# A change to a kernel

A Trainium2 kernel in raw Bass. Each change is traced through the code before it is run; then its result is given, and at the end why.

## The inputs

The reference program's inputs, by name, type and shape:

~~~text
x: float32 [128, 64, 128]
ctx_1024: float32 [128, 64, 128]
itok_BxS_0_4095: int32 [128, 64]
itok_BxS_0_511: int32 [128, 64]
L0_xattn_Wq: float32 [128, 128]
L0_xattn_bq: float32 [128]
L0_xattn_Wk: float32 [128, 128]
L0_xattn_bk: float32 [128]
L0_xattn_Wv: float32 [128, 128]
L0_xattn_bv: float32 [128]
L0_xattn_Wo: float32 [128, 128]
L0_xattn_bo: float32 [128]
L0_ffn_w1: float32 [512, 128]
L0_ffn_b1: float32 [512]
L0_ffn_w2: float32 [128, 512]
L0_ffn_b2: float32 [128]
L1_xattn_Wq: float32 [128, 128]
L1_xattn_bq: float32 [128]
L1_xattn_Wk: float32 [128, 128]
L1_xattn_bk: float32 [128]
L1_xattn_Wv: float32 [128, 128]
L1_xattn_bv: float32 [128]
L1_xattn_Wo: float32 [128, 128]
L1_xattn_bo: float32 [128]
L1_ffn_sim_matrix: float32 [128, 16]
L1_ffn_gates: float32 [16]
L1_ffn_q_proj: float32 [16, 128, 128]
L1_ffn_k_proj: float32 [16, 128, 128]
L1_ffn_v_proj: float32 [16, 128, 128]
L1_ffn_o_proj: float32 [16, 128, 128]
L2_xattn_Wq: float32 [128, 128]
L2_xattn_Wkv: float32 [16, 128]
L2_xattn_Wc: float32 [128, 128]
L2_ffn_attn_nw: float32 [128]
L2_ffn_attn_nb: float32 [128]
L2_ffn_wg: float32 [128, 8]
L2_ffn_inter_w: float32 [8, 128, 512]
L2_ffn_inter_b: float32 [8, 512]
L2_ffn_output_w: float32 [8, 512, 128]
L2_ffn_output_b: float32 [8, 128]
L2_ffn_res_inter_w: float32 [128, 512]
L2_ffn_res_inter_b: float32 [512]
L2_ffn_res_output_w: float32 [512, 128]
L2_ffn_res_output_b: float32 [128]
L2_ffn_res_coef: float32 [128, 2]
L3_xattn_kv_pos_ids: int32 [64]
L3_xattn_Wq: float32 [128, 128]
L3_xattn_Wkv: float32 [128, 256]
L3_xattn_Wo: float32 [128, 128]
L3_ffn_W_in: float32 [128, 512]
L3_ffn_b_in: float32 [512]
L3_ffn_W_out: float32 [512, 128]
L3_ffn_b_out: float32 [128]
~~~

## The kernel

This version passes the check below. Parts that the changes do not touch are left out, as marked.

~~~python
from contextlib import ExitStack
from collections import namedtuple
import concourse.bass as bass
import numpy as np
from concourse import mybir
ALU = mybir.AluOpType
ACT = mybir.ActivationFunctionType
AX_X = mybir.AxisListType.X
F32 = mybir.dt.float32
BF16 = mybir.dt.bfloat16
I32 = mybir.dt.int32
P = 128
D = 128
S = 64
H = 16
HD = D // H
TG = 4
GT = TG * P
SG = GT // S
LANES = 2
# ... lines 21 to 32 left out
class Chain:
    def __init__(self, eng, sem, i=None, per=0):
        self.eng, self.sem, self.i, self.per, self.n = eng, sem, i, per, 0
    def did(self, ins):
        ins.then_inc(self.sem, 1)
        self.n += 1
        return self.n
    def wait(self, n=None):
        n = self.n if n is None else n
        self.eng.wait_ge(self.sem, n if self.i is None else self.per * self.i + n)
    def close(self):
        assert self.i is None or self.per == self.n, f"a round has {self.n} steps, not {self.per}"
def wait(eng, sem, value):
    if not isinstance(value, int) or value > 0:
        eng.wait_ge(sem, value)
def settle(eng, k):
    eng.sem_inc(k.settled, 1)
def pipeline(eng, count, parts, unroll=2, behind=2):
# ... lines 51 to 71 left out
def sems(nc, ctx, phase, names):
    s = namedtuple("Semaphores", names)(*(nc.alloc_semaphore(f"{phase}_{n}") for n in names.split()))
    def give_back():
        nc.clear_and_free_semaphores(list(s))
        nc.all_engine_barrier()
    ctx.callback(give_back)
    return s
# ... lines 79 to 89 left out
        last = dve.tensor_scalar(h[:, j, :], k.x[:, t, :], k.mv[:, t, 0:1], k.rstd[:, bass.ds(t, 1)],
                                 ALU.subtract, ALU.mult)
# ... lines 92 to 103 left out
        last = dve.bn_aggr(k.mvn[:, u, j, :], k.bn6[:, u, j, :])
# ... lines 105 to 123 left out
    chain = Chain(dve, s.stats_chain, g, tiles)
# ... lines 125 to 129 left out
        last = dve.bn_aggr(k.mvn[:, par, j, :], k.bn6[:, par, j, :])
# ... lines 131 to 147 left out
def four_transposes(pe, k, out, src):
    for j in range(TG):
        last = pe.transpose(out[:, P * j:P * j + P], src[:, j, :], k.ident[:, :])
    return last
def phase_start(nc, k):
    with ExitStack() as ctx:
# ... lines 154 to 156 left out
        loaded = (s.x0, s.x1, s.x2, s.x3)
        bn6 = ctx.enter_context(nc.sbuf_tensor("start_bn6", [P, k.NT, 6], F32))
        block = ctx.enter_context(nc.Block())
        @block.sync
        def _(sp):
            x = k.dram["x"].rearrange("(t p) c -> p t c", p=P)
            for n in range(PIECES):
                sp.dma_start(k.x[:, TP * n:TP * n + TP, :], x[:, TP * n:TP * n + TP, :]).then_inc(loaded[n], 16)
            sp.dma_start(k.consts[:, :], k.dram["consts"]).then_inc(s.consts, 16)
        @block.gpsimd
        def _(pool):
            pool.memset(k.pad[:, :], 0.0).then_inc(k.started, 1)
# ... lines 169 to 187 left out
def phase_l0_attention(nc, k):
    d = k.dram
    with ExitStack() as ctx:
        def sb(name, shape, dt=F32):
            return ctx.enter_context(nc.sbuf_tensor(f"l0a_{name}", shape, dt))
# ... lines 193 to 196 left out
        bias = sb("bias", [P, 3 * D])
        rest = sb("rest", [P, 3 * D])
        part = sb("part", [P, 3, 3 * D], BF16)
        rows = sb("rows", [P, 3 * D], BF16)
# ... lines 201 to 218 left out
        block = ctx.enter_context(nc.Block())
        @block.sync
        def _(sp):
            for n, name in enumerate(("L0_xattn_Wq", "L0_xattn_Wk", "L0_xattn_Wv", "L0_xattn_Wo")):
                sp.dma_start(w[:, n, :], d[name]).then_inc(s.weights, 16)
            sp.dma_start(bias[:, :], d["L0_xattn_bqko"]).then_inc(s.weights, 16)
            sp.dma_start(bv[:, :], d["L0_xattn_bv"]).then_inc(s.weights, 16)
            def load(g, m):
                wait(sp, s.v_psum, g - 1)
                wait(sp, s.ctx_loaded, 16 * g)
                sp.dma_start(ctxT[:, m, :], d["ctxT"][:, bass.ds(g * GT, GT)]).then_inc(s.ctx_loaded, 16)
            pipeline(sp, k.NG, [(0, load)])
# ... lines 231 to 326 left out
        def _(pool):
            def copy_mv(g, m):
                pool.wait_ge(s.stats_ready, g + 1)
                settle(pool, k)
                pool.tensor_copy(k.mv[:, bass.ds(TG * g, TG), :], k.mvn[:, 0]).then_inc(s.mv_copied, 1)
            pipeline(pool, k.NG, [(3, copy_mv)])
# ... lines 333 to 398 left out
def phase_l0_ffn(nc, k):
    d = k.dram
    FC = F0 // P
    RING4 = 4
    with ExitStack() as ctx:
        def sb(name, shape, dt=F32):
            return ctx.enter_context(nc.sbuf_tensor(f"l0f_{name}", shape, dt))
        s = sems(nc, ctx, "l0f", "var_ready std_ready rstd_ready weights b1_loaded cleared w_chain w_part w_sum w_ready half_ready rms_var rms_std "
# ... lines 407 to 418 left out
        sx = sb("sx", [P, RING4, 6, TG])
        sh = sb("sh", [P, RING4, 8, TG])
        q = sb("q", [P, 2, TG, D], BF16)
        qT = sb("qT", [P, 2, GT], BF16)
        back = sb("back", [P, 2, P])
        h2 = sb("h2", [P, RING4, TG, F0])
        sq = sb("sq", [P, 2, TG, F0], BF16)
# ... lines 426 to 432 stand in the diff
        back_psum = ps[4][0:TG, GT // 2:GT // 2 + P]
        AMAX, R, STEP, LEVELS, BACK, MEAN, POWER, FACTOR = range(8)
        block = ctx.enter_context(nc.Block())
        @block.sync
        def _(sp):
            for dst, name in ((w1f, "L0_ffn_w1T"), (w2f, "L0_ffn_w2T"), (b2, "L0_ffn_b2")):
                sp.dma_start(dst[:, :], d[name]).then_inc(s.weights, 16)
            sp.wait_ge(s.cleared, 1)
# ... lines 441 to 452 stand in the diff
                pe.wait_ge(s.w_part, n + 1)
                pe.matmul(ps[n][:, 0:1], k.ones[:, 0:P], wsum[:, n:n + 1], start=True, stop=True).then_inc(s.w_sum, 1)
# ... lines 455 to 463 left out
            def up(g, m):
                pe.wait_ge(s.qT_ready, g + 1)
                for j in range(TG):
                    wait(pe, s.gelu_ready, TG * (g - 1) + j + 1)
                    pe.matmul(ps[j], qT[:, m % 2, P * j:P * j + P], w1[:, :], start=True, stop=False, skip_group_check=True)
                    pe.matmul(ps[j], back[:, m % 2, :], b1[:, j, :], start=False, stop=True, skip_group_check=True).then_inc(s.h_psum, 1)
# ... lines 470 to 477 left out
            def down(g, m):
                pe.wait_ge(s.q2T_ready, g + 1)
                wait(pe, s.xn_ready, g)
# ... lines 481 to 523 left out
        def _(pool):
# ... lines 525 to 541 left out
            def copy_mv(g, m):
                pool.wait_ge(s.stats_ready, g + 1)
                settle(pool, k)
                pool.tensor_copy(k.mv[:, bass.ds(TG * g, TG), :], k.mvn[:, 0]).then_inc(s.mv_copied, 1)
# ... lines 546 to 627 left out
def attention_core(nc, k, name, r, softmax_scale, wo_name, mask=None, bo=None):
    assert k.NT % TG == 0
    with ExitStack() as ctx:
        def sb(n, shape, dt=F32):
            return ctx.enter_context(nc.sbuf_tensor(f"{name}_{n}", shape, dt))
# ... lines 633 to 644 left out
        ps = k.psum
        block = ctx.enter_context(nc.Block())
        scores = k.banks[:, 0:4, 0:4 * S].rearrange("p a (b n) -> p a b n", n=S)
        oT_psum, sum_psum = ps[6][:, 0:P], ps[6][:, P:2 * P]
        y_psum = ps[7].rearrange("p (t c) -> p t c", c=D)
        @block.sync
        def _(sp):
            sp.dma_start(wo[:, :], k.dram[wo_name]).then_inc(s.weights, 16)
            sp.dma_start(orow[:, :], k.dram[bo or "zero_row"]).then_inc(s.weights, 16)
        @block.gpsimd
        def _(pool):
# ... lines 656 to 684 left out
            def copy_mv(t, j):
                if j == TG - 1:
                    pool.wait_ge(s.stats_ready, t + 1)
                    settle(pool, k)
                    pool.tensor_copy(k.mv[:, bass.ds(t - TG + 1, TG), :], k.mvn[:, 0]).then_inc(s.mv_copied, TG)
# ... lines 690 to 740 left out
        def _(act):
            def copy_pT(t, j):
                act.wait_ge(s.pT_psum, t + 1)
                wait(act, s.o_psum, t - 1)
                act.copy(pT[:, j % 2].rearrange("p a n -> p (a n)"), k.banks[:, 4:6, :].rearrange("p a n -> p (a n)")).then_inc(s.pT_ready, 1)
            def exp(t, j):
                act.wait_ge(s.centred, t + 1)
                all_heads = prob[:, j % 2].rearrange("p a n -> p (a n)")
                act.activation(all_heads, all_heads, ACT.Exp, scale=softmax_scale).then_inc(s.exp_ready, 1)
            pipeline(act, k.NT, [(2, copy_pT), (1, exp)], unroll=TG)
# ... lines 751 to 790 left out
def residents(nc, k, ctx, name, segments=None):
# ... lines 792 to 796 left out
def store_v2(dve, k, r, g):
    for p in range(2):
        half = slice(64 * p, 64 * p + 64)
        out = r.v2[half, bass.ds(SG * g, SG), :].rearrange("k q (j n) -> k q j n", n=HD)
        psum = k.banks[half, 6:8, :].rearrange("k b (q j n) -> k (b q) j n", j=HD, n=2 * HD)[:, :, :, HD * p:HD * p + HD]
        last = dve.tensor_scalar(out, psum, 0.0, None, ALU.add)
# ... lines 803 to 805 left out
RING = 2 * TG
class AttentionCore:
    def __init__(self, nc, k, ctx, s, name, softmax_scale, bias=None, v_pairs=H // 2):
        def sb(n, shape, dt=F32):
            return ctx.enter_context(nc.sbuf_tensor(f"{name}_{n}", shape, dt))
        self.k, self.s, self.scale, self.bias, self.v_pairs = k, s, softmax_scale, bias, v_pairs
# ... lines 812 to 820 left out
        ps = k.psum
# ... lines 822 to 825 left out
        self.y_psum = ps[5].rearrange("p (t c) -> p t c", c=D)
    def clear_v(self, pool, done):
        pool.memset(self.vbd[:, :, :, :, :].rearrange("p a b c d -> p (a b c d)"), 0.0).then_inc(done, 1)
    def score(self, pe, t, r, mask=None):
# ... lines 830 to 833 left out
        if mask is not None:
            for a in range(2):
                rows = slice(64 * a, 64 * a + 64)
# ... lines 837 to 840 left out
        for a in range(2):
            rows = slice(64 * a, 64 * a + 64)
# ... lines 843 to 909 left out
        chain = Chain(dve, s.stats_chain, tile, 1)
# ... lines 911 to 931 left out
    def copy_mv(self, pool, t, r):
        k, s = self.k, self.s
        if r % TG == TG - 1:
            pool.wait_ge(s.stats_ready, t + 1)
            settle(pool, k)
            pool.tensor_copy(k.mv[:, bass.ds(t - TG + 1, TG), :], k.mvn[:, 0]).then_inc(s.mv_copied, TG)
    def v_slots(self, u, p):
        half = slice(64 * p, 64 * p + 64)
        return self.vbd[half, u].rearrange("k q (a e) (f n) -> k (q a) (e f) n", e=2, f=2)[:, :, 0:4:3, HD * p:HD * p + HD]
def phase_l1_attention(nc, k):
    with ExitStack() as ctx:
        def sb(name, shape, dt=F32):
            return ctx.enter_context(nc.sbuf_tensor(f"l1a_{name}", shape, dt))
        s = sems(nc, ctx, "l1a", CORE_SEMS + "var_ready std_ready rstd_ready bk_ready cleared ctx_loaded hT_psum hT_ready q_psum k_psum v_psum row_psum row_ready")
        orow = sb("orow", [P, D])
        core = AttentionCore(nc, k, ctx, s, "l1a", float(HD) ** -0.5, orow[:, :])
# ... lines 948 to 956 left out
        block = ctx.enter_context(nc.Block())
# ... lines 958 to 971 left out
        def _(pool):
            core.clear_v(pool, s.cleared)
            pool.wait_ge(s.row_ready, 1)
            pipeline(pool, k.NT, [(8, lambda t, r: core.copy_mv(pool, t, r)), (1, lambda t, r: core.add_bias(pool, t, r))],
                     unroll=RING, behind=8)
# ... lines 977 to 1060 left out
    shape = [P, z.shape[1], z.shape[2]]
# ... lines 1062 to 1067 left out
def weave(eng, count, deepest, step, unroll=2, behind=2):
# ... lines 1069 to 1086 left out
        def sb(name, shape, dt=F32):
            return ctx.enter_context(nc.sbuf_tensor(f"l1f_{name}", shape, dt))
# ... lines 1089 to 1116 left out
        ps = k.psum
        h_bank, att_bank, rw_bank, y_bank, q_bank, k_bank, v_bank, out_bank = ps
        block = ctx.enter_context(nc.Block())
# ... lines 1120 to 1137 left out
        def _(pool):
            pipeline(pool, k.NG, [(2, lambda g, m: xb_pool(pool, k, s, g, m)),
                                  (3, lambda g, m: x_copy_pool(pool, k, s, g, m))])
# ... lines 1141 to 1361 left out
                def add(xn):
                    dve.tensor_tensor(xn, k.xb[:, m], y_bank.rearrange("p (t c) -> p t c", c=D), ALU.add).then_inc(s.xn_ready, 1)
# ... lines 1364 to 1383 left out
def phase_l2_attention(nc, k):
    with ExitStack() as ctx:
        def sb(name, shape, dt=F32):
            return ctx.enter_context(nc.sbuf_tensor(f"l2c_{name}", shape, dt))
        s = sems(nc, ctx, "l2a", CORE_SEMS + "var_ready std_ready rstd_ready cleared shift_ready ctx_loaded h_ready hT_psum hT_ready "
                 "q_psum q_copied choice_psum hot_chain hot_ready kvw_ready hotT_psum hotT_ready k_psum v_psum v_copied")
        core = AttentionCore(nc, k, ctx, s, "l2a", float(HD) ** -0.5, v_pairs=2)
# ... lines 1391 to 1409 left out
        block = ctx.enter_context(nc.Block())
# ... lines 1411 to 1413 left out
        def _(sp):
            for dst, name in ((wq, "L2_xattn_WqT"), (wkv, "L2_xattn_WkvT"), (core.wo, "L2_xattn_WcT")):
                sp.dma_start(dst[:, :], k.dram[name]).then_inc(s.weights, 16)
            def load(g, u):
                wait(sp, s.kvw_ready, TG * (g - 1))
                wait(sp, s.ctx_loaded, 16 * g)
                sp.dma_start(ctxT[:, u, :], k.dram["ctxT"][:, bass.ds(g * GT, GT)]).then_inc(s.ctx_loaded, 16)
            pipeline(sp, k.NG, [(0, load)])
        @block.gpsimd
        def _(pool):
            pool.memset(hot[:, :, :].rearrange("p t n -> p (t n)"), 0.0).then_inc(s.cleared, 1)
            core.clear_v(pool, s.cleared)
            def keep_q(at, u):
                pool.wait_ge(s.q_copied, at + TG)
                wait(pool, s.score_psum, at - TG)
                pool.tensor_copy(core.qT[:, u, :], q[:, u, :]).then_inc(s.q_ready, TG)
            pipeline(pool, k.NT, [(16, lambda t, r: core.copy_mv(pool, t, r)), (9, at_group(keep_q))], unroll=RING, behind=8)
# ... lines 1431 to 1515 left out
        def _(dve):
# ... lines 1517 to 1520 left out
            def choose(at, u):
                go = lambda ins: ins.then_inc(s.hot_chain, 1)
                wide = lambda ap: ap.unsqueeze(2).to_broadcast([P, TG, S])
                count = k.count128[:, S:P].unsqueeze(1).to_broadcast([P, TG, S])
# ... lines 1525 to 1534 left out
                for b in range(2):
                    rows = slice(S * b, S * b + S)
# ... lines 1537 to 1542 left out
            def spread_v(at, u):
                dve.wait_ge(s.v_copied, at + TG)
                wait(dve, s.o_psum, at - TG)
                for p in range(2):
                    half = slice(64 * p, 64 * p + 64)
                    slots = core.vbd[half, u].rearrange("k q e (f n) -> k q (e f) n", f=2)[:, :, 0:4:3, HD * p:HD * p + HD]
                    last = dve.tensor_copy(slots, v[half, u].unsqueeze(2).to_broadcast([64, SG, 2, HD]))
                last.then_inc(s.v_ready, TG)
            pipeline(dve, k.NT, [(12, lambda t, r: core.centre(dve, t, r)), (14, lambda t, r: core.normalise(dve, t, r)),
                                 (15, lambda t, r: core.new_x(dve, t, r)), (6, at_group(choose)), (8, at_group(store_v)),
                                 (10, at_group(spread_v))],
                     unroll=RING, behind=8)
# ... lines 1555 to 1558 left out
def l3_projections(nc, k, r):
    NP = k.NT + 1
    with ExitStack() as ctx:
        def sb(name, shape, dt=F32):
            return ctx.enter_context(nc.sbuf_tensor(f"l3p_{name}", shape, dt))
# ... lines 1564 to 1581 left out
        ps = k.psum
        block = ctx.enter_context(nc.Block())
        @block.sync
        def _(sp):
            for dst, name in ((wq, "L3_xattn_Wq2"), (wk, "L3_xattn_Wk2"), (wv, "L3_xattn_Wv"), (posi, "positions"), (segi, "segments")):
                sp.dma_start(dst[:, :], k.dram[name]).then_inc(s.weights, 16)
            def load(g, m):
                wait(sp, s.v_psum, g - 1)
                wait(sp, s.ctx_loaded, 48 * g)
                group = k.dram["ctxT"][:, bass.ds(g * GT, GT)]
                sp.dma_start(ctxT[:, m, :], group).then_inc(s.ctx_loaded, 16)
                for copy in range(2):
                    sp.dma_start(ctx2[:, m, :, copy, :], group.rearrange("c (q n) -> c q n", n=S)).then_inc(s.ctx_loaded, 16)
            pipeline(sp, k.NG, [(0, load)])
        @block.tensor
        def _(pe):
# ... lines 1598 to 1603 left out
            def both(bank, lhsT, w):
# ... lines 1605 to 1649 left out
        def _(dve):
# ... lines 1651 to 1654 left out
            flat = lambda ap: ap.rearrange("p a b -> p (a b)")
# ... lines 1656 to 1713 left out
        block = ctx.enter_context(nc.Block())
        @block.vector
        def _(dve):
            chain = Chain(dve, s.chain)
            chain.wait(chain.did(dve.tensor_tensor(away[:, :, :], k.count64.unsqueeze(1).to_broadcast([P, k.NT, S]),
                                                   r.segments[:, :].unsqueeze(2).to_broadcast([P, k.NT, S]), ALU.subtract)))
            chain.wait(chain.did(dve.tensor_scalar(far[:, :, :], away[:, :, :], float(-LOOKBACK), NEG, ALU.is_lt, ALU.mult)))
            chain.wait(chain.did(dve.tensor_scalar(away[:, :, :], away[:, :, :], 0.0, NEG, ALU.is_gt, ALU.mult)))
            chain.wait(chain.did(dve.tensor_tensor(masks[:, :, :], away[:, :, :], far[:, :, :], ALU.add)))
# ... lines 1723 to 1743 left out
        def sb(name, shape, dt=F32):
            return ctx.enter_context(nc.sbuf_tensor(f"l3f_{name}", shape, dt))
# ... lines 1746 to 1766 left out
        block = ctx.enter_context(nc.Block())
        @block.sync
        def _(sp):
            for dst, name in ((w.in_T, "L3_ffn_W_inT"), (w.wout, "L3_ffn_W_out")):
                sp.dma_start(dst[:, :, :].rearrange("p a b -> p (a b)"), k.dram[name]).then_inc(s.weights, 16)
            for dst, name in ((w.b_in, "L3_ffn_b_in"), (w.b_out, "L3_ffn_b_out")):
                sp.dma_start(dst[:, :], k.dram[name]).then_inc(s.weights, 16)
        @block.tensor
        def _(pe):
            pe.wait_ge(s.win_ready, 1)
            for c in range(FC):
                last = pe.transpose(k.psum[0][:, P * c:P * c + P], w.in_T[:, c, :], k.ident)
            last.then_inc(s.win_psum, 1)
        @block.scalar
        def _(act):
            finish_stats_act(act, k, s)
            act.wait_ge(s.win_psum, 1)
            act.copy(w.win[:, :, :].rearrange("p a b -> p (a b)"), k.psum[0])
        @block.gpsimd
        def _(pool):
            most_of_all(pool, s, w, 0)
# ... lines 1788 to 1822 left out
def l3_ffn_up(nc, k, w):
    FC = F0 // P
    with ExitStack() as ctx:
        def sb(name, shape, dt=F32):
            return ctx.enter_context(nc.sbuf_tensor(f"l3u_{name}", shape, dt))
# ... lines 1828 to 1832 left out
        ps = k.psum
        block = ctx.enter_context(nc.Block())
# ... lines 1835 to 1849 left out
        def _(act):
# ... lines 1851 to 1855 left out
            def gelu(g, m):
                act.wait_ge(s.f_psum, g + 1)
                settle(act, k)
                for c in range(FC):
                    last = act.activation(w.hidden[:, c, bass.ds(GT * g, GT)], ps[4 + c], ACT.Gelu,
                                          bias=w.b_in[:, c:c + 1], scale=w.scale[:, 0, c:c + 1])
# ... lines 1862 to 1864 left out
        def _(pool):
            most_of_all(pool, s, w, 1)
# ... lines 1867 to 1894 left out
def l3_ffn_down(nc, k, w):
    FC = F0 // P
    with ExitStack() as ctx:
        def sb(name, shape, dt=F32):
            return ctx.enter_context(nc.sbuf_tensor(f"l3d_{name}", shape, dt))
        s = sems(nc, ctx, "l3d", "scale_chain f_chain f_ready y_psum xb_ready xn_ready stored")
        f = sb("f", [P, 2, FC, GT])
        ps = k.psum
        out = k.dram["out"].rearrange("(t p) c -> p t c", p=P)
        block = ctx.enter_context(nc.Block())
        @block.gpsimd
        def _(pool):
            def store(g, m):
                pool.wait_ge(s.xn_ready, g + 1)
                wait(pool, s.stored, 16 * g)
                settle(pool, k)
                pool.dma_start(out[:, bass.ds(TG * g, TG), :], k.xn[:, m]).then_inc(s.stored, 16)
            pipeline(pool, k.NG, [(1, lambda g, m: xb_pool(pool, k, s, g, m, w.b_out)), (2, store)])
            pool.wait_ge(s.stored, 16 * k.NG)
        @block.tensor
        def _(pe):
            def down(g, m):
                pe.wait_ge(s.f_ready, g + 1)
                wait(pe, s.xn_ready, g - 1)
                for j in range(TG):
                    for c in range(FC):
                        last = pe.matmul(ps[m][:, D * j:D * j + D], f[:, m, c, P * j:P * j + P], w.wout[:, c, :],
                                         start=(c == 0), stop=(c == FC - 1))
                last.then_inc(s.y_psum, 1)
            pipeline(pe, k.NG, [(0, down)])
        @block.vector
        def _(dve):
            chain = Chain(dve, s.scale_chain)
            activation_scale(dve, chain, w, 1)
            def quantise(g, m):
                chain = Chain(dve, s.f_chain, g, 2)
                wait(dve, s.y_psum, g - 1)
                chain.wait(chain.did(dve.tensor_scalar(f[:, m], w.hidden[:, :, bass.ds(GT * g, GT)], w.most[:, 1:2], ROUND, ALU.mult, ALU.add)))
                chain.wait(chain.did(dve.tensor_scalar(f[:, m], f[:, m], ROUND, A_MOST, ALU.subtract, ALU.min)))
                dve.tensor_scalar(f[:, m], f[:, m], -A_MOST - 1, None, ALU.max).then_inc(s.f_ready, 1)
                chain.close()
            def new_x(g, m):
                dve.wait_ge(s.y_psum, g + 1)
                dve.wait_ge(s.xb_ready, g + 1)
                wait(dve, s.stored, 16 * (g - 1))
                dve.scalar_tensor_tensor(out=k.xn[:, m], in0=ps[m].rearrange("p (t c) -> p t c", c=D), scalar=w.inv[:, 1:2],
                                         in1=k.xb[:, m], op0=ALU.mult, op1=ALU.add).then_inc(s.xn_ready, 1)
            pipeline(dve, k.NG, [(0, quantise), (1, new_x)])
EXPERTS = 8
def phase_l2_ffn(nc, k):
    FC = F0 // P
    with ExitStack() as ctx:
# ... lines 1947 to 1957 stand in the diff
def l2_ffn_gate(nc, k, w):
    FC = F0 // P
    N = EXPERTS + 2
    RING4 = 4
    with ExitStack() as ctx:
        def sb(name, shape, dt=F32):
            return ctx.enter_context(nc.sbuf_tensor(f"l2g_{name}", shape, dt))
        s = sems(nc, ctx, "l2g", "var_ready std_ready rstd_ready weights sets norm_chain norm_var norm_std h_ready aT_psum aT_ready "
                 "logit_psum g_chain shift_ready gate_exp hot_ready run_ready count_psum slot_chain slots_ready sent0 sent1 sent2 sent3 "
                 "f_psum f_ready y_psum xn_ready stats_chain stats_ready mv_copied consts_ready")
        sent = (s.sent0, s.sent1, s.sent2, s.sent3)
        wg = sb("wg", [P, N])
        w1 = sb("w1", [P, FC, P])
        b1 = sb("b1", [P, FC])
        w2 = sb("w2", [P, FC, D])
        b2 = sb("b2", [1, GT])
# ... lines 1974 to 1980 stand in the diff
        work = sb("work", [P, 2, 4, TG])
        coef = sb("coef", [P, RING4, TG, 2])
        hot = sb("hot", [P, 2, TG + 1, EXPERTS], BF16)
        tri = sb("tri", [P, P], BF16)
        ones = sb("ones", [P, P], BF16)
        base = sb("base", [1, TG, EXPERTS], BF16)
        one = sb("one", [P, 6, TG])
        place = sb("place", [P, TG, EXPERTS])
        slot = sb("slot", [P, 2, TG], I32)
        f = sb("f", [P, 2, FC, GT])
        a_bank, logit_bank, y_bank, count_bank = k.psum[0:4]
        up_banks = k.psum[4:8]
        block = ctx.enter_context(nc.Block())
        @block.sync
        def _(sp):
            for dst, name in ((wg, "L2_ffn_wg_coef"), (b1, "L2_ffn_res_inter_b"), (b2, "L2_ffn_res_output_b_x4"),
                              (w.nw, "L2_ffn_attn_nw"), (w.nb, "L2_ffn_attn_nb")):
                sp.dma_start(dst[:, :], k.dram[name]).then_inc(s.weights, 16)
            for dst, name in ((w1, "L2_ffn_res_inter_w"), (w2, "L2_ffn_res_output_w")):
                sp.dma_start(dst[:, :, :].rearrange("p a b -> p (a b)"), k.dram[name]).then_inc(s.weights, 16)
            for n in range(2):
                sp.dma_start(w.sets[:, n, :], k.dram["L2_ffn_expert_sets"][P * n:P * n + P, :]).then_inc(s.sets, 16)
            sp.wait_ge(s.sets, 16 * 2)
        @block.gpsimd
        def _(pool):
# ... lines 2006 to 2008 left out
            def scatter(g, m):
                pool.wait_ge(s.slots_ready, g + 1)
                settle(pool, k)
                for j in range(TG):
                    pool.indirect_dma_start(out=w.sent, out_offset=bass.IndirectOffsetOnAxis(ap=slot[:, m % 2, j:j + 1], axis=0),
                                            in_=h[:, m, j, :], in_offset=None).then_inc(sent[m], 16)
            def copy_mv(g, m):
                pool.wait_ge(s.stats_ready, g + 1)
                settle(pool, k)
                pool.tensor_copy(k.mv[:, bass.ds(TG * g, TG), :], k.mvn[:, m % 2]).then_inc(s.mv_copied, 1)
            pipeline(pool, k.NG, [(3, scatter), (3, copy_mv)], unroll=RING4)
            for done in sent:
                pool.wait_ge(done, 16 * k.NT // RING4)
        @block.tensor
        def _(pe):
            pe.wait_ge(s.weights, 16 * 7)
            pe.wait_ge(s.consts_ready, 2)
# ... lines 2026 to 2032 stand in the diff
                for j in range(TG):
                    last = pe.matmul(logit_bank[:, N * j:N * j + N], aT[:, m % 2, P * j:P * j + P], wg[:, :], start=True, stop=True)
                last.then_inc(s.logit_psum, 1)
                wait(pe, s.f_ready, g)
                for c in range(FC):
                    last = pe.matmul(up_banks[c], w1[:, c, :], aT[:, m % 2, :], start=True, stop=True)
                last.then_inc(s.f_psum, 1)
            def down(g, m):
                pe.wait_ge(s.f_ready, g + 1)
                wait(pe, s.xn_ready, g)
# ... lines 2043 to 2047 left out
                last.then_inc(s.y_psum, 1)
            def count(g, m):
# ... lines 2050 to 2065 left out
        def _(act):
# ... lines 2067 to 2078 left out
            def gelu(g, m):
                act.wait_ge(s.f_psum, g + 1)
                wait(act, s.y_psum, g - 1)
                for c in range(FC):
                    last = act.activation(f[:, m % 2, c, :], up_banks[c], ACT.Gelu_apprx_tanh, bias=b1[:, c:c + 1])
                last.then_inc(s.f_ready, 1)
            pipeline(act, k.NG, [(2, exp), (2, gelu), (1, scale)], unroll=RING4)
        @block.vector
        def _(dve):
# ... lines 2088 to 2092 left out
            dve.tensor_scalar(both[:, :], both[:, :], 1e-12, None, ALU.add).then_inc(s.norm_var, 1)
# ... lines 2094 to 2097 left out
            chain.did(dve.tensor_tensor(lift[:, :], k.rstd[:, :], k.mv[:, :, 0], ALU.mult))
            dve.wait_ge(s.norm_std, 1)
            go(dve.reciprocal(both[:, :], both[:, :]))
            go(dve.tensor_tensor(both[:, :], both[:, :], k.rstd[:, :], ALU.mult))
            dve.wait_ge(s.weights, 16 * 7)
            def norm(g, m):
# ... lines 2104 to 2112 stand in the diff
                                      ALU.mult, ALU.subtract)
            groups = ((slice(0, EXPERTS), 0, EXPERTS), (slice(EXPERTS, N), 1, 2))
            wide = lambda ap, n: ap.unsqueeze(2).to_broadcast([P, TG, n])
            def shift(g, m):
                chain = Chain(dve, s.g_chain, g, 12)
                G = gates[:, m % 2]
# ... lines 2119 to 2126 left out
                dve.tensor_tensor(G[:, :, groups[1][0]], lg[:, :, groups[1][0]], wide(V(1), 2), ALU.subtract).then_inc(s.shift_ready, 1)
            def gate(g, m):
# ... lines 2129 to 2131 left out
                G = gates[:, m % 2]
# ... lines 2133 to 2140 left out
                z, count, chosen = G[:, :, groups[0][0]], k.count8, hot[:, m % 2, 0:TG, :]
# ... lines 2142 to 2155 left out
            def slots(g, m):
# ... lines 2157 to 2159 left out
                sent_to, left, keep, spare = (one[:, n, :] for n in range(4))
                token = k.token[:, bass.ds(TG * g, TG)]
# ... lines 2162 to 2164 left out
                go(dve.tensor_reduce(sent_to, place[:, :, :], AX_X, ALU.add))
                go(dve.scalar_tensor_tensor(out=left, in0=index, scalar=float(-w.cap), in1=sent_to, op0=ALU.mult, op1=ALU.add))
                chain.did(dve.tensor_scalar(keep, left, float((EXPERTS + 1) * w.cap), None, ALU.is_lt))
                go(dve.scalar_tensor_tensor(out=spare, in0=sent_to, scalar=float(w.slots), in1=token, op0=ALU.subtract, op1=ALU.subtract))
                go(dve.tensor_tensor(spare, spare, keep, ALU.mult))
# ... lines 2170 to 2176 stand in the diff
            def new_x(g, m):
                chain = Chain(dve, s.stats_chain, g, TG)
                dve.wait_ge(s.y_psum, g + 1)
# ... lines 2180 to 2182 left out
                last.then_inc(s.xn_ready, 1)
                dve.wait_ge(s.xn_ready, g + 1)
# ... lines 2185 to 2188 left out
                wait(dve, s.mv_copied, g - 1)
# ... lines 2190 to 2192 left out
                last.then_inc(s.stats_ready, 1)
                chain.close()
            pipeline(dve, k.NG, [(2, shift), (0, norm), (2, gate), (3, new_x), (2, slots)], unroll=RING4, behind=2 * RING4)
def l2_ffn_experts(nc, k, w):
    FC = F0 // P
    C = min(GT, w.cap)
    CT = C // P
    per = w.cap // C
# ... lines 2201 to 2212 stand in the diff
        ps = k.psum
        items = EXPERTS * per
        block = ctx.enter_context(nc.Block())
# ... lines 2216 to 2225 stand in the diff
        @block.tensor
        def _(pe):
            def turn(n, m):
# ... lines 2229 to 2235 stand in the diff
                wait(pe, s.sets, (n - m % per) * (16 // per) - 16)
                wait(pe, s.f_ready, n)
                for c in range(FC):
                    last = pe.matmul(ps[4 + c][:, 0:C], w1[:, expert(m), P * c:P * c + P], rT[:, m % 2, :], start=True, stop=True)
                last.then_inc(s.f_psum, 1)
            def down(n, m):
                pe.wait_ge(s.f_ready, n + 1)
                wait(pe, s.y_ready, n - 1)
# ... lines 2244 to 2247 left out
                last.then_inc(s.y_psum, 1)
            pipeline(pe, items, [(1, up), (0, turn), (2, down)], unroll=2 * per, behind=2 * per)
        @block.scalar
        def _(act):
            def scale(n, m):
                act.wait_ge(s.rT_psum, n + 1)
                wait(act, s.f_psum, n - 1)
                act.activation(rT[:, m % 2, :], ps[0][:, 0:C], ACT.Identity, bias=w.nb[:, 0:1], scale=w.nw[:, 0:1]).then_inc(s.rT_ready, 1)
            def gelu(n, m):
                act.wait_ge(s.f_psum, n + 1)
                wait(act, s.y_psum, n - 1)
                for c in range(FC):
                    last = act.activation(f[:, m % 2, c, :], ps[4 + c][:, 0:C], ACT.Gelu_apprx_tanh, bias=b1[:, expert(m), c:c + 1])
                last.then_inc(s.f_ready, 1)
            pipeline(act, items, [(1, gelu), (0, scale)], unroll=2 * per)
        @block.vector
# ... lines 2264 to 2273 stand in the diff
                if m % per == 0 and not (isinstance(n, int) and n < 2 * per):
                    pool.wait_ge(s.y_ready, n - per)
                    wait(pool, s.sets, n * (16 // per) - 32)
                    settle(pool, k)
# ... lines 2278 to 2324 stand in the diff
    return {
        "ident": np.eye(P),
        "ones": np.ones((P, P)),
# ... lines 2328 to 2346 left out
    at, columns = 0, {}
# ... lines 2348 to 2351 left out
def build_program(nc, dram, tokens):
    NT = tokens // P
    with ExitStack() as ctx:
        k = Core()
        k.dram, k.NT, k.NG = dram, NT, NT // TG
        k.x = ctx.enter_context(nc.sbuf_tensor("x", [P, NT, D], F32))
        k.mv = ctx.enter_context(nc.sbuf_tensor("mean_var", [P, NT, 2], F32))
# ... lines 2359 to 2361 left out
        k.mvn = ctx.enter_context(nc.sbuf_tensor("mvn", [P, LANES, TG, 2], F32))
# ... lines 2363 to 2365 left out
        k.pad = ctx.enter_context(nc.sbuf_tensor("pad", [P, 1], F32))
        k.bn6 = ctx.enter_context(nc.sbuf_tensor("bn6", [P, LANES, TG, 6], F32))
# ... lines 2368 to 2377 left out
        k.ident = constant("ident")
# ... lines 2379 to 2382 left out
        k.before = constant("before")
        k.token = constant("token")
# ... lines 2385 to 2391 left out
        k.headmask8 = constant("headmask8")
        k.twin = constant("twin")
        k.pairsum = constant("pairsum")
# ... lines 2395 to 2401 stand in the diff
        phase_l1_attention(nc, k)
        phase_l1_ffn(nc, k)
        phase_l2_attention(nc, k)
# ... lines 2405 to 2407 left out
def kernel(**inputs):
# ... lines 2409 to 2418 left out
    def rows(v):
# ... lines 2420 to 2477 left out
~~~

## The check

Each version is built for the chip and then run in the instruction-level simulator with its race detector on. The run must end, and the outputs must be finite and agree with the reference within bounds. A version can fail by a data race, a semaphore race, a deadlock, NaN or inf, wrong values, a read of memory that it has not written, or a refusal by the build. The simulator fills memory that was never written with NaN and refuses most reads of bytes that still belong to an earlier tile.

## Change 1, to the kernel above

~~~diff
--- before.py
+++ after.py
@@ -426,7 +426,7 @@
         q2 = sb("q2", [P, 2, TG, F0], BF16)
         q2T = sb("q2T", [P, 2, TG, F0], BF16)
         half = sb("half", [P, TG])
-        zero_cols = 2048
+        zero_cols = 2064
         zero = sb("zero", [P, zero_cols])
         ps = k.psum
         psb = [p.bitcast(BF16) for p in ps]
@@ -441,12 +441,15 @@
             for j in range(TG):
                 sp.dma_start(b1[j:j + 1, j, :], d["L0_ffn_b1"]).then_inc(s.b1_loaded, 16)
             sp.wait_ge(s.zeroed, 1)
-            slots = EXPERTS * k.cap
-            n = slots // P * D
-            sent = k.sent[0:slots, :].rearrange("(p r) c -> p (r c)", p=P)
-            for at in range(0, n, zero_cols):
-                sp.dma_start(sent[:, at:at + zero_cols], zero[:, :]).then_inc(s.zero_stored, 16)
-            sp.wait_ge(s.zero_stored, 16 * (n // zero_cols))
+            stores = 0
+            for rows, count in ((k.sent, EXPERTS * k.cap), (k.answers, k.NT * P)):
+                flat = rows[0:count, :].rearrange("(p r) c -> p (r c)", p=P)
+                n = flat.shape[1]
+                for at in range(0, n, zero_cols):
+                    end = min(n, at + zero_cols)
+                    sp.dma_start(flat[:, at:end], zero[:, 0:end - at]).then_inc(s.zero_stored, 16)
+                    stores += 1
+            sp.wait_ge(s.zero_stored, 16 * stores)
         @block.tensor
         def _(pe):
             for n in range(2):
@@ -1947,11 +1950,11 @@
         def sb(name, shape, dt=F32):
             return ctx.enter_context(nc.sbuf_tensor(f"l2f_{name}", shape, dt))
         set_cols = F0 + FC * D + FC + D
-        w = namedtuple("L2Ffn", "cap slots set_cols sets gate back nw nb sent answers")(
+        w = namedtuple("L2Ffn", "cap slots set_cols sets gate nw nb sent answers")(
             cap=k.cap, slots=EXPERTS * k.cap, set_cols=set_cols, sets=sb("sets", [P, 2, set_cols]),
-            gate=sb("gate", [P, k.NT]), back=sb("back", [P, k.NT], I32),
+            gate=sb("gate", [P, k.NT]),
             nw=sb("nw", [P, 1]), nb=sb("nb", [P, 1]), sent=k.sent,
-            answers=nc.dram_tensor("l2f_answers", (EXPERTS * k.cap, D), F32, kind="Internal").ap())
+            answers=k.answers)
         l2_ffn_gate(nc, k, w)
         l2_ffn_experts(nc, k, w)
         l2_ffn_gather(nc, k, w)
@@ -1974,7 +1977,7 @@
         both = sb("both", [P, k.NT])
         gain = sb("gain", [P, k.NT])
         lift = sb("lift", [P, k.NT])
-        h = sb("h", [P, RING4, TG, D])
+        h = sb("h", [P, RING4, TG, D + 1])
         xb = sb("xb", [P, RING4, TG, D])
         aT = sb("aT", [P, 2, GT])
         gates = sb("gates", [P, 2, TG, N])
@@ -2026,7 +2029,7 @@
             def turn(g, m):
                 pe.wait_ge(s.h_ready, g + 1)
                 wait(pe, s.aT_ready, g)
-                four_transposes(pe, k, a_bank, h[:, m]).then_inc(s.aT_psum, 1)
+                four_transposes(pe, k, a_bank, h[:, m, :, 0:D]).then_inc(s.aT_psum, 1)
             def up(g, m):
                 pe.wait_ge(s.aT_ready, g + 1)
                 wait(pe, s.shift_ready, g)
@@ -2104,9 +2107,9 @@
                 wait(dve, sent[m], 16 * (g - m))
                 for j in range(TG):
                     t = TG * g + j
-                    last = dve.tensor_scalar(h[:, m, j, :], k.x[:, bass.ds(t, 1), :], k.mv[:, bass.ds(t, 1), 0],
-                                             both[:, bass.ds(t, 1)], ALU.subtract, ALU.mult)
-                last.then_inc(s.h_ready, 1)
+                    dve.tensor_scalar(h[:, m, j, 0:D], k.x[:, bass.ds(t, 1), :], k.mv[:, bass.ds(t, 1), 0],
+                                      both[:, bass.ds(t, 1)], ALU.subtract, ALU.mult)
+                dve.tensor_scalar(h[:, m, :, D], k.token[:, bass.ds(TG * g, TG)], 1.0, None, ALU.add).then_inc(s.h_ready, 1)
                 for j in range(TG):
                     t = TG * g + j
                     dve.tensor_scalar(xb[:, m, j, :], k.x[:, bass.ds(t, 1), :], gain[:, bass.ds(t, 1)], lift[:, bass.ds(t, 1)],
@@ -2170,7 +2173,6 @@
                 wait(dve, sent[(m + 2) % RING4], 16 * (g - m + (RING4 if m >= 2 else 0)))
                 chain.did(dve.scalar_tensor_tensor(out=slot[:, m % 2, :], in0=spare, scalar=float(w.slots), in1=token,
                                                    op0=ALU.add, op1=ALU.add))
-                dve.tensor_scalar(w.back[:, bass.ds(TG * g, TG)], sent_to, float(w.slots - 1), None, ALU.min)
                 go(dve.tensor_tensor(best, best, keep, ALU.mult))
                 dve.tensor_tensor(w.gate[:, bass.ds(TG * g, TG)], best, coef[:, m, :, 1], ALU.mult).then_inc(s.slots_ready, 1)
                 chain.close()
@@ -2201,12 +2203,15 @@
     with ExitStack() as ctx:
         def sb(name, shape, dt=F32):
             return ctx.enter_context(nc.sbuf_tensor(f"l2e_{name}", shape, dt))
-        s = sems(nc, ctx, "l2e", "sets rows_loaded rT_psum rT_ready f_psum f_ready y_psum y_ready stored")
+        s = sems(nc, ctx, "l2e", "sets rows_loaded rT_psum rT_ready f_psum f_ready y_psum y_ready token_chain token_ready stored0 stored1")
+        stored = (s.stored0, s.stored1)
         w1 = w.sets[:, :, 0:F0]
         w2 = w.sets[:, :, F0:F0 + FC * D].rearrange("p s (c n) -> p s c n", n=D)
         b1 = w.sets[:, :, F0 + FC * D:F0 + FC * D + FC]
         b2 = w.sets[:, :, w.set_cols - D:]
-        rows = sb("rows", [P, 2, CT, D])
+        rows = sb("rows", [P, 2, CT, D + 1])
+        spare = sb("spare", [P, CT])
+        token = sb("token", [P, 2, CT], I32)
         rT = sb("rT", [P, 2, C])
         f = sb("f", [P, 2, FC, C])
         y = sb("y", [P, 2, CT, D])
@@ -2216,10 +2221,13 @@
         d = k.dram
         def expert(m):
             return (m // per) % 2
+        def half(n, m):
+            return (n - m % 2) // 2 if isinstance(n, int) else n // 2
         @block.sync
         def _(sp):
             def load(n, m):
                 wait(sp, s.rT_psum, n - 1)
+                wait(sp, s.token_ready, n - 1)
                 wait(sp, s.rows_loaded, 16 * n)
                 sp.dma_start(rows[:, m % 2], w.sent[bass.ds(C * n, C), :].rearrange("(t p) c -> p t c", p=P)).then_inc(s.rows_loaded, 16)
             pipeline(sp, items, [(0, load)], unroll=2 * per)
@@ -2229,7 +2237,7 @@
                 pe.wait_ge(s.rows_loaded, 16 * (n + 1))
                 wait(pe, s.rT_ready, n)
                 for j in range(CT):
-                    last = pe.transpose(ps[0][:, P * j:P * j + P], rows[:, m % 2, j, :], k.ident)
+                    last = pe.transpose(ps[0][:, P * j:P * j + P], rows[:, m % 2, j, 0:D], k.ident)
                 last.then_inc(s.rT_psum, 1)
             def up(n, m):
                 pe.wait_ge(s.rT_ready, n + 1)
@@ -2264,10 +2272,22 @@
         def _(dve):
             def bias(n, m):
                 dve.wait_ge(s.y_psum, n + 1)
-                wait(dve, s.stored, 16 * (n - 1))
+                wait(dve, stored[m % 2], 16 * CT * half(n, m))
                 dve.tensor_tensor(y[:, m % 2], ps[2 + m % 2][:, 0:CT * D].rearrange("p (t c) -> p t c", c=D),
                                   b2[:, expert(m), :].unsqueeze(1).to_broadcast([P, CT, D]), ALU.add).then_inc(s.y_ready, 1)
-            pipeline(dve, items, [(2, bias)], unroll=2 * per)
+            def address(n, m):
+                dve.wait_ge(s.rows_loaded, 16 * (n + 1))
+                wait(dve, stored[m % 2], 16 * CT * half(n, m))
+                slot = k.token[:, bass.ds(CT * n, CT)]
+                named = rows[:, m % 2, :, D]
+                dve.tensor_scalar(spare[:, :], named, 0.0, None, ALU.is_equal).then_inc(s.token_chain, 1)
+                dve.wait_ge(s.token_chain, 3 * n + 1)
+                dve.tensor_tensor(spare[:, :], spare[:, :], slot, ALU.mult).then_inc(s.token_chain, 1)
+                dve.wait_ge(s.token_chain, 3 * n + 2)
+                dve.scalar_tensor_tensor(out=spare[:, :], in0=named, scalar=-1.0, in1=spare[:, :], op0=ALU.add, op1=ALU.add).then_inc(s.token_chain, 1)
+                dve.wait_ge(s.token_chain, 3 * n + 3)
+                dve.tensor_copy(token[:, m % 2, :], spare[:, :]).then_inc(s.token_ready, 1)
+            pipeline(dve, items, [(2, bias), (1, address)], unroll=2 * per)
         @block.gpsimd
         def _(pool):
             def load_set(n, m):
@@ -2278,47 +2298,65 @@
                     pool.dma_start(w.sets[:, expert(m), :], d["L2_ffn_expert_sets"][bass.ds(n * (P // per), P), :]).then_inc(s.sets, 16)
             def store(n, m):
                 pool.wait_ge(s.y_ready, n + 1)
-                wait(pool, s.stored, 16 * n)
+                pool.wait_ge(s.token_ready, n + 1)
                 settle(pool, k)
-                pool.dma_start(w.answers[bass.ds(C * n, C), :].rearrange("(t p) c -> p t c", p=P), y[:, m % 2]).then_inc(s.stored, 16)
+                for j in range(CT):
+                    pool.indirect_dma_start(out=w.answers, out_offset=bass.IndirectOffsetOnAxis(ap=token[:, m % 2, j:j + 1], axis=0),
+                                            in_=y[:, m % 2, j, :], in_offset=None).then_inc(stored[m % 2], 16)
             pipeline(pool, items, [(0, load_set), (2, store)], unroll=2 * per, behind=2 * per)
-            pool.wait_ge(s.stored, 16 * items)
+            for done in stored:
+                pool.wait_ge(done, 16 * CT * items // 2)
 def l2_ffn_gather(nc, k, w):
     RING4 = 4
     with ExitStack() as ctx:
-        s = sems(nc, ctx, "l2h", "got0 got1 got2 got3 x_chain bn_ready")
-        gathered = (s.got0, s.got1, s.got2, s.got3)
+        s = sems(nc, ctx, "l2h", "got0 got1 got2 got3 xn_ready stats_chain stats_ready mv_copied")
+        loaded = (s.got0, s.got1, s.got2, s.got3)
         rows = ctx.enter_context(nc.sbuf_tensor("l2h_rows", [P, k.NT, D], F32))
-        bn6 = ctx.enter_context(nc.sbuf_tensor("l2h_bn6", [P, k.NT, 6], F32))
         block = ctx.enter_context(nc.Block())
+        @block.sync
+        def _(sp):
+            for g in range(k.NG):
+                if g >= RING4:
+                    sp.wait_ge(loaded[g % RING4], 16 * (g // RING4))
+                sp.dma_start(rows[:, TG * g:TG * g + TG, :], w.answers[GT * g:GT * g + GT, :].rearrange("(t p) c -> p t c", p=P))\
+                    .then_inc(loaded[g % RING4], 16)
         @block.gpsimd
         def _(pool):
-            for g in range(k.NG):
-                if g >= RING4:
-                    pool.wait_ge(gathered[g % RING4], 16 * TG * (g // RING4))
-                for j in range(TG):
-                    t = TG * g + j
-                    pool.indirect_dma_start(out=rows[:, t, :], out_offset=None, in_=w.answers,
-                                            in_offset=bass.IndirectOffsetOnAxis(ap=w.back[:, t:t + 1], axis=0))\
-                        .then_inc(gathered[g % RING4], 16)
+            def copy_mv(g, m):
+                pool.wait_ge(s.stats_ready, g + 1)
+                settle(pool, k)
+                pool.tensor_copy(k.mv[:, bass.ds(TG * g, TG), :], k.mvn[:, m % 2]).then_inc(s.mv_copied, 1)
+            pipeline(pool, k.NG, [(2, copy_mv)], unroll=RING4)
         @block.vector
         def _(dve):
-            def aggregate(g):
-                dve.wait_ge(s.bn_ready, TG * (g + 1))
+            def add(g, m):
+                if isinstance(g, int):
+                    dve.wait_ge(loaded[m], 16 * (g // RING4 + 1))
+                else:
+                    dve.wait_ge(loaded[m], 4 * (g - m) + 16)
+                    settle(dve, k)
+                for j in range(TG):
+                    t = TG * g + j
+                    x = k.x[:, bass.ds(t, 1), :]
+                    last = dve.scalar_tensor_tensor(out=x, in0=rows[:, bass.ds(t, 1), :], scalar=w.gate[:, bass.ds(t, 1)], in1=x,
+                                                    op0=ALU.mult, op1=ALU.add)
+                last.then_inc(s.xn_ready, 1)
+            def stats(g, m):
+                chain = Chain(dve, s.stats_chain, g, TG)
+                dve.wait_ge(s.xn_ready, g + 1)
+                wait(dve, s.stats_ready, g - 1)
                 settle(dve, k)
-                for t in range(TG * g, TG * g + TG):
-                    dve.bn_aggr(k.mv[:, t, :], bn6[:, t, :])
-            for g in range(k.NG):
-                dve.wait_ge(gathered[g % RING4], 16 * TG * (g // RING4 + 1))
-                for t in range(TG * g, TG * g + TG):
-                    dve.scalar_tensor_tensor(out=k.x[:, t, :], in0=rows[:, t, :], scalar=w.gate[:, t:t + 1], in1=k.x[:, t, :],
-                                             op0=ALU.mult, op1=ALU.add).then_inc(s.x_chain, 1)
-                for t in range(TG * g, TG * g + TG):
-                    dve.wait_ge(s.x_chain, t + 1)
-                    dve.bn_stats(bn6[:, t, :], k.x[:, t, :]).then_inc(s.bn_ready, 1)
-                if g:
-                    aggregate(g - 1)
-            aggregate(k.NG - 1)
+                for j in range(TG):
+                    chain.did(dve.bn_stats(k.bn6[:, m % 2, j, :], k.x[:, bass.ds(TG * g + j, 1), :]))
+                chain.close()
+            def aggregate(g, m):
+                dve.wait_ge(s.stats_chain, TG * g + TG)
+                wait(dve, s.mv_copied, g - 1)
+                dve.memset(k.pad[:, :], 0.0)
+                for j in range(TG):
+                    last = dve.bn_aggr(k.mvn[:, m % 2, j, :], k.bn6[:, m % 2, j, :])
+                last.then_inc(s.stats_ready, 1)
+            pipeline(dve, k.NG, [(2, aggregate), (0, add), (1, stats)], unroll=RING4)
 def constant_parts():
     p = np.arange(P)
     n = np.arange(P)
@@ -2395,7 +2433,8 @@
         k.banks = ctx.enter_context(nc.psum_tensor("banks", [P, 8, BANK], F32))
         k.psum = [k.banks[:, b, :] for b in range(8)]
         k.cap = max(4, -(-k.NT * P // EXPERTS))
-        k.sent = nc.dram_tensor("l2f_sent", (EXPERTS * k.cap + k.NT * P, D), F32, kind="Internal").ap()
+        k.sent = nc.dram_tensor("l2f_sent", (EXPERTS * k.cap + k.NT * P, D + 1), F32, kind="Internal").ap()
+        k.answers = nc.dram_tensor("l2f_answers", (k.NT * P + EXPERTS * k.cap, D), F32, kind="Internal").ap()
         phase_start(nc, k)
         phase_l0_attention(nc, k)
         phase_l0_ffn(nc, k)
~~~

### Trace

1. Hunks in order.
 - `zero_cols` 2048 to 2064: SBUF `zero` grows 64 bytes per partition.
 - The sync stores now clear `k.sent` and `k.answers`, with the end clipped; `zero_stored` counts `16 * stores`.
 - `w.back` goes; `answers` becomes `k.answers`.
 - `h` gets D + 1 columns; the transposes take `0:D`.
 - `norm` writes column D as `k.token + 1`, and `h_ready` moves to that instruction.
 - The `w.back` write is removed from `slots`.
 - Experts: `rows` is D + 1 wide; new `spare`, `token`, `token_chain`, `token_ready`, `stored0`, `stored1`; `half()`; load waits on `token_ready`; transposes take `0:D`.
 - Experts DVE: `bias` has a new wait, and `address` is new. Pool: `store` becomes CT indirect scatters.
 - Gather: plain loads on sync, `add`/`stats`/`aggregate` on DVE, `copy_mv` on Pool.
 - `k.sent` is D + 1 wide; `k.answers` has NT*P + EXPERTS*cap rows.

2. Zero stores. Do they cover what is read? For `k.sent`, count = 8*cap. With cap = NT*16 (NT of at least 2), count is NT*128 rows, so n = NT*129 columns per partition. Since 2064 = 16*129, NT = 16 gives one store and NT = 20 gives [0:2064] and [2064:2580]. For `k.answers`, n = NT*128; NT = 20 gives 2560, so 2064 and then 496. `end = min(n, at + zero_cols)` clips both, and each store adds 16, so `16 * stores` is the exact total. The rows past `count` are left unwritten in both tensors. The memset of `zero` is in left-out lines; its use of `zero_cols` is not shown.

3. `norm`. `h[:, m, j, 0:D]` is written four times, then `h[:, m, :, D]`, which carries `then_inc(s.h_ready, 1)`. VectorE is a strict FIFO queue in the Trainium skill's PSUM page, so the last instruction stands for the earlier writes as before. The shapes are [P, TG] on both sides. The ring wait `wait(dve, sent[m], 16 * (g - m))` stands ahead of all five: group 4, m 0 asks 64, the four scatters of group 0. The scatter source `h[:, m, j, :]` is 129 wide and matches a row of `k.sent`. Column D therefore brings token + 1 to the slot row.

4. What range has `k.token`? The `slots` code forms `spare = (sent_to - slots) - token`, multiplies by `keep`, and adds `slots + token`. A kept token goes to `sent_to`; a dropped one goes to `slots + token`. `k.sent` has `EXPERTS * k.cap + k.NT * P` rows, so token must lie in 0 to NT*P - 1. The constant's own line is left out, but every unkept row must fit inside that tensor, with a row of its own. The gate line multiplies `best` by `keep`, so a dropped token gets gate 0.

5. Expert loads and addresses, as semaphores. Load n waits `rT_psum` n - 1 and `token_ready` n - 1, so buffer n % 2 is free after turn and address of n - 2. Address 0 waits `rows_loaded` 16, then `token_chain` 1, 2, 3; item 5 waits 16, 17, 18; the last waits up to 3*items. Each dependent DVE read has its wait. The next item's first write of `spare` follows the copy that read it in the same FIFO.

6. `half`. Item 0 and item 1 give 0; item 2 gives 1, item 3 gives (3 - 1) // 2 = 1. The wait is `16 * CT * 1` on `stored0` for item 2, which is all CT scatters of item 0. In the loop form `n // 2` gives the same for odd n. All older scatters of that parity are finished, and the next of that parity needs this item's `y_ready` and `token_ready`, so no other increment can meet the wait. The final wait `16 * CT * items // 2` is even-split because items is 8*per. For a cycle: at tick n + 1 DVE runs bias n - 1, then address n, which needs store n - 2, which needs bias n - 2 of the tick before. No loop closes.

7. Values of `address`, filled slot. Slot row with token 700: named = 701, `is_equal` 0 gives 0, times slot gives 0, then 701 - 1 + 0 = 700. Row 700 of `w.answers` is written. These integers are well below 2^24, so fp32 is exact.

8. Values of `address`, empty slot. The row is the zeros stored in layer 0, so named = 0 and `is_equal` gives 1. `slot = k.token[:, bass.ds(CT * n, CT)]` holds the slot's own row number i = C*n + P*t + p, since rows are loaded as `(t p) c -> p t c`. The product is i, and the last step gives 0 - 1 + i = i - 1. Does i - 1 lie in the spare part of `answers`? That part begins at NT*P. With `slots` about NT*P, i - 1 lies in -1 to NT*P - 2, which is the token part. Slot 300 empty writes row 299, the row for token 299's answer. No line adds NT*P + 1, although the tensor has EXPERTS*cap extra rows that nothing now addresses.

9. Is any slot empty? cap is ceil(NT*P / 8), so total capacity equals the number of tokens. Unless all eight experts receive exactly cap tokens, some overflow and equally many slots stay empty. `keep`, the spare rows and the zero fill exist for that case.

10. What does an empty slot's y contain? Its zero row becomes `nb` after scaling, passes both matmuls and the bias, and yields a finite, generally nonzero row. Where token i - 1 was served by an earlier item, the later empty slot overwrites its answer. Where its item is later, the true answer wins. The tails of early experts hit tokens in the early part, whose experts are spread over all eight, so both occur. The two items' scatters may also be in flight together, as parities 0 and 1 are separate; neighbouring items hitting one row would be unordered DRAM writes. Row -1 appears only if slot 0 is empty, that is, expert 0 gets no token.

11. Gather. `loaded[m]` waits `4 * (g - m) + 16`: g 4, m 0 gives 32, equal to `16 * (4 // 4 + 1)`. Sync issues group 4 only after group 0's 16. `stats` g waits `stats_ready` g - 1, freeing `bn6` slot g % 2; `aggregate` waits `mv_copied` g - 1 before `mvn` g % 2 is reused. `aggregate` waits TG*g + TG on `stats_chain`, matched by four `did` calls. A dropped token reads zeros or a stray finite row times gate 0, so no NaN. A kept token whose row was overwritten adds gate times another row to `k.x`.

12. Weighing. Synchronisation, widths and counts close. The fault is the missing offset in the empty-slot address: stray expert answers replace those of real kept tokens, with a nonzero gate. That can give finite wrong values on an imbalanced routing. A race report on colliding scatters is possible, depending on how data-dependent rows are compared; an out-of-range -1 is rarer. The forecast is wrong values in the output.

Verdict before the run: it gives wrong values (chance of passing: 8 in 100).

### Result

The version failed with a data race.

~~~text
RaceCondition: Single-core race (core 0)
WRITE(l2f_answers) without proper synchronization with prior op WRITE(l2f_answers) that updates l2e_stored0 to 80, but this WRITE only waited on l2e_stored0 >= 64 since its last clear or decrement (162 increments before that are not counted). Both are SDMA packets (numbered per (queue, engine) ring, over the whole run, in the order their producers registered them): prior is packet #73 on SWDGE queue 0 (qPoolDynamic) engine 4; current is packet #74 on SWDGE queue 0 (qPoolDynamic) engine 10: different SDMA engines of one queue, and nothing but a waited semaphore orders packets across engines. Re [cut]
Prior Instruction I-17038 :  PL DMACopy out=[dt.float32@l2f_answers_set:[[128, 16384], [1, 128]]] in=[dt.float32@l2e_y_set:[[1024, 128], [1, 128]], dt.int32@l2e_token_set:[[8, 128], [1, 1]], R[Pool_last_index_17036]] queue=qPoolDynamic mode=Copy oob_is_err=True cce_op=AluOpType.bypass single_packet=False ant_dge_precooked=False  update:S[l2e_stored0]+=16
Current Instruction I-17041 :  PL DMACopy out=[dt.float32@l2f_answers_set:[[128, 16384], [1, 128]]] in=[dt.float32@l2e_y_set+128:[[1024, 128], [1, 128]], dt.int32@l2e_token_set+1:[[8, 128], [1, 1]], R[Pool_last_index_17039]] queue=qPoolDynamic mode=Copy oob_is_err=True cce_op=AluOpType.bypass single_packet=False ant_dge_precooked=False  update:S[l2e_stored0]+=16
~~~

## Trying a fix

Step 8 found it: an empty slot's i - 1 is a token row. I-17038 and I-17041 are likely item 2's scatters j = 0 and 1 (`stored0` 64 to 80), on engines 4 and 10. The repair adds `k.NT * P + 1` before the product, giving unique spare rows.

~~~diff
--- before.py
+++ after.py
@@ -2283,5 +2283,6 @@
                 dve.tensor_scalar(spare[:, :], named, 0.0, None, ALU.is_equal).then_inc(s.token_chain, 1)
                 dve.wait_ge(s.token_chain, 3 * n + 1)
-                dve.tensor_tensor(spare[:, :], spare[:, :], slot, ALU.mult).then_inc(s.token_chain, 1)
+                dve.scalar_tensor_tensor(out=spare[:, :], in0=slot, scalar=float(k.NT * P + 1), in1=spare[:, :],
+                                         op0=ALU.add, op1=ALU.mult).then_inc(s.token_chain, 1)
                 dve.wait_ge(s.token_chain, 3 * n + 2)
                 dve.scalar_tensor_tensor(out=spare[:, :], in0=named, scalar=-1.0, in1=spare[:, :], op0=ALU.add, op1=ALU.add).then_inc(s.token_chain, 1)
~~~

A filled slot still gives its token; an empty slot i gives `NT * P + i`, below the row count of `k.answers` and exact in fp32. All rows are then distinct, so unordered scatters cannot meet, and no real answer is overwritten. Instruction count, waits and tiles stay the same. The risk is a second fault in the new gather phase, which the failed run probably never reached; its counts close on paper, so a pass is likely. Chance of passing: 89 in 100.

The patched version failed with a data race.

~~~text
RaceCondition: Single-core race (core 0)
WRITE(l2e_spare) without proper synchronization with prior op READ(l2e_spare) which is DVE instruction #4194, but this WRITE is only synchronized with DVE instructions through #4193.
Prior Instruction I-16980 : DVE TensorCopy wait:S[l2e_token_chain]>=R[DVE_tmp_16977] out=[dt.int32@l2e_token_set:[[8, 128], [1, 4]]] in=[dt.float32@l2e_spare_set:[[4, 128], [1, 4]]]  update:S[l2e_token_ready]++1
Current Instruction I-16988 : DVE TensorScalarPtr wait:S[l2e_stored1]>=448 out=[dt.float32@l2e_spare_set:[[4, 128], [1, 4]]] in=[dt.float32@l2e_rows_set+644:[[1032, 128], [129, 4]], 0] op0=AluOpType.is_equal reverse0=False op1=AluOpType.bypass reverse1=False apply_transpose=False is_tensor_scalar_addr=False is_scalar_tensor_tensor=False is_tensor_tensor_scan=False negate_second_output=False  update:S[l2e_token_chain]++1
~~~

### A second try, on top of the first

The collision of answer rows is gone; the run got past it, and a second fault that it hid now shows. The wait `stored1` >= 448 is 16 * 4 * 7, so I-16988 is the `is_equal` of item 15; I-16980 is item 14's `tensor_copy`, still reading the single `spare`. Step 5 trusted the queue for this reuse, but queue order is not completion. `token_chain` proves the sum before the copy, #4193; the copy, #4194, raises only `token_ready`, on which VectorE never waits. `stored1` and `rows_loaded` imply copies of older items only. The change's single `spare` in `address` sets it off. The first write of item n must wait for `token_ready` n; a second buffer would cost space and is not needed.

~~~diff
--- before.py
+++ after.py
@@ -2279,4 +2279,5 @@
                 dve.wait_ge(s.rows_loaded, 16 * (n + 1))
                 wait(dve, stored[m % 2], 16 * CT * half(n, m))
+                wait(dve, s.token_ready, n)
                 slot = k.token[:, bass.ds(CT * n, CT)]
                 named = rows[:, m % 2, :, D]
~~~

Before item n writes `spare`, `token_ready` n now proves that the copy of item n - 1 has finished. That copy stands earlier in VectorE's own stream, so no cycle can form, and the next increment follows the wait. Item 0 skips the wait. The remaining risk is the gather phase, still unreached: its reuse of `bn6` and `mvn` is guarded by `stats_ready` and `mv_copied`, which favours a pass. Chance of passing: 86 in 100.

The patched version passed the check.

The pass confirms that the offset and the `token_ready` wait together close both races; the patched version was not run on a chip. The first try had the offset without the wait and ended in the second race; the wait without the offset was not run. The patch cures both faults and keeps the whole change. The first try placed the risk of a second fault in the gather phase; it stood in `address`, in the expert phase. That `k.token` holds each slot's own row number rests on a constant whose values are in left-out lines; the pass agrees with it.

## Why change 1 failed

Nothing orders DMAs across engines except a waited semaphore, as the message and the Trainium skill's DMA page say. Before the change, each item's one plain store had rows of its own, and a wait stood between stores. The second rule: queue order on one engine is not completion. A chip is harmed by the first fault too: which answer survives is undecided, and even ordered writes can leave a kept token another row's answer. For the second fault the runs show only that the check refuses it, not that a chip would give a wrong result.

The trace in hindsight. Step 8 found the cause: "No line adds NT*P + 1". Step 12 went wrong in ranking finite wrong values first and calling a race only "possible". Its claim that synchronisation closes is false too. Step 10 looked for unordered writes solely between items ("parities 0 and 1 are separate"); it did not visit the four scatters of one item. Step 6 counted their increments without noting that the `for j in range(CT)` loop in `store` has no wait between them. Colliding rows there are a race, and with the detector on that stops the run before any output is compared. The patched version keeps these scatters unordered and passes, so the check evidently compares actual rows.

Step 5 closed the reuse of `spare` on the FIFO alone, and the first try's run showed that this is not enough for the check.

To carry over. Where scatters write one tensor with no waits between them, prove that every computed row, those of empty slots included, is unique. If rows can repeat, forecast the race ahead of the wrong values that the repeat also causes. Where a scratch tile is reused by the next item, look for a wait, direct or through other waits, that proves its last reader done, even on the same engine.
